# A change to a kernel

A Trainium2 kernel in raw Bass. Each change is traced through the code before it is run; then its result is given, and at the end why.

## The inputs

From the reference program:

~~~python
kernel_name = 'mk_gnn_preln_d4_gnn_r16_60fa2c'
~~~

The reference program's inputs, by name, type and shape:

~~~text
x: float32 [6250, 16]
src: int32 [206250]
dst: int32 [206250]
edge_attr_16: float32 [206250, 16]
edge_attr_8: float32 [206250, 8]
edge_type_90: int32 [206250]
L0_gnn_W1: float32 [16, 32]
L0_gnn_b1: float32 [32]
L0_gnn_W2: float32 [32, 16]
L0_gnn_b2: float32 [16]
L1_gnn_W_msg: float32 [16, 256]
L1_gnn_b_msg: float32 [256]
L1_gnn_W_attn: float32 [16, 256]
L1_gnn_b_attn: float32 [256]
L2_gnn_Ws: float32 [16, 16]
L2_gnn_Wa: float32 [1, 48]
L2_gnn_weight: float32 [30, 16, 16]
L2_gnn_w_comp: float32 [90, 30]
L3_gnn_root_w: float32 [16, 16]
L3_gnn_root_b: float32 [16]
L3_gnn_edge_w: float32 [8, 256]
L3_gnn_edge_b: float32 [256]
~~~

## The kernel

This version passes the check below. Parts that the changes do not touch are left out, as marked.

~~~python
import concourse.bass as bass
from concourse import mybir
from contextlib import ExitStack
N, E, F = 6250, 206250, 16
P = 125
C = E // P
J = N // P
R = 90
NB = 30
D8 = 8
BL = 50
NBL = C // BL
HALF = (NBL - 1) // 2
# ... lines 14 to 20 left out
CH = F * F
ROW = 3 * CH
AR = 35200
KX = 6 * F + 3
TW = F + 1
K9 = D8 + 1
PW = F * K9
BIG = 1e38
FAR = 1.0e6
EPS = 1e-5
# ... lines 31 to 48 stand in the diff
    ALU, ACT, AX = mybir.AluOpType, mybir.ActivationFunctionType, mybir.AxisListType
    X = AX.X
    ctx = ExitStack()
    with ctx:
        def sb(name, shape, dt=f32):
            return ctx.enter_context(nc.sbuf_tensor(name, shape, dt))
        def dram(name, shape, dt=f32):
            return nc.dram_tensor(name, shape, dt).ap()
        sems = {}
        def S(name):
            if name not in sems:
# ... lines 60 to 75 stand in the diff
        h = sb("h", [P, J, F])
# ... lines 77 to 80 left out
        keep = sb("keep", [P, C])
        gate_e = sb("gate_e", [P, C])
# ... lines 83 to 96 left out
        ident = sb("ident", [128, 128])
# ... lines 98 to 102 left out
        small = sb("small", [128, 1060])
# ... lines 104 to 109 left out
        srci = sb("srci", [P, C], i32)
        irel = sb("irel", [P, C], i32)
# ... lines 112 to 118 stand in the diff
        headb = sb("headb", [P, 2 * F])
        arena = sb("arena", [128, AR])
        def ar(a, n):
            return arena[0:P, a:a + n]
        SR = ar(22400, 2 * BL * 2 * F)
        EA = ar(25600, 2 * BL * F)
        def one_hots(L, ats):
            return [ar(at, NG * q * QW // 2).bitcast(bf16).rearrange("p (g c) -> p g c", g=NG)
                    for at, q in zip(ats, CHUNKS[L])]
        def codes(L, ats):
            return [arena[:, at:at + XP[L] * P // 2].bitcast(fp16) for at in ats]
# ... lines 130 to 153 stand in the diff
        XT = arena[0:KX, o:o + 3 * B1 * P // 2].bitcast(bf16).rearrange("p (s c) -> p s c", s=3); o += 3 * B1 * P // 2
        W6 = arena[0:KX, o:o + CH].bitcast(bf16); o += CH
# ... lines 156 to 173 left out
        typi = ar(o, C).bitcast(i32); o += C
# ... lines 175 to 180 left out
        lnum = ar(o, C).bitcast(i32); o += C
        work = ar(o, C).bitcast(i32); o += C
# ... lines 183 to 190 stand in the diff
        XN = ar(8000, J * 48).bitcast(bf16).rearrange("p (j k) -> p j k", k=6 * F)
        NT6 = arena[0:6 * F, 10500:10500 + J * P // 2].bitcast(bf16)
        WR6 = arena[0:6 * F, 13700:13700 + R * TW // 2].bitcast(bf16)
        WRB = arena[0:F, 14500:14500 + 3 * R * TW // 2].bitcast(bf16).rearrange("p (a c) -> p a c", a=3)
        NS = ar(20000, J * 2 * F)
        nodeT = arena[0:F, 22000:22000 + J * P]
        PS = ctx.enter_context(nc.psum_tensor("PS", [128, 4096], f32))
# ... lines 198 to 200 left out
        d_end = dram("d_end", [N, 1], i32)
        d_kr = dram("d_kr", [E, 2])
# ... lines 203 to 208 stand in the diff
        d_nn = dram("d_nn", [N, PW])
        d_run = {k: dram(f"d_run_{k}", [E, WIDTH[k]]) for k in NARROW}
# ... lines 211 to 223 left out
        def blocks(step, half, fori):
            step(0, 0, 0, True)
            step(1, 1, 0, True)
            with fori(1, half) as k:
                step(2 * k, 0, k, False)
                step(2 * k + 1, 1, k, False)
            step(2 * half, 0, half, False)
        def lagged(step, half, fori):
            step(0, 0, 0, True, None)
            step(1, 1, 0, True, (0, 0, 0, True))
            step(2, 0, 1, False, (1, 1, 0, True))
            with fori(1, half - 1) as k:
                step(2 * k + 1, 1, k, False, (2 * k, 0, k, False))
                step(2 * k + 2, 0, k + 1, False, (2 * k + 1, 1, k, False))
            step(2 * half - 1, 1, half - 1, False, (2 * half - 2, 0, half - 1, False))
            step(2 * half, 0, half, False, (2 * half - 1, 1, half - 1, False))
# ... lines 240 to 250 left out
        def _(sp):
# ... lines 252 to 285 left out
            sp.dma_start(nodes(d_end), endpos[:, :]).then_inc(S("d_end"), 16)
# ... lines 287 to 296 stand in the diff
            sp.dma_start(w3[:, 0:PW].rearrange("i (o k) -> i o k", k=K9)[:, :, D8:K9],
                         A["L3_gnn_edge_b"].rearrange("(o i) -> i o", i=F).unsqueeze(2), allow_slow_non_contiguous=True).then_inc(S("l_w3"), 16)
            sp.dma_start(w3[:, PW:PW + F], A["L3_gnn_root_w"]).then_inc(S("l_w3"), 16)
            sp.wait_ge(S("l_w3"), 16 * 10)
            for a in range(LANES):
# ... lines 302 to 315 stand in the diff
                        sp.dma_start(EA[:, s * BL * F:(s + 1) * BL * F],
                                     ea16[:, bass.ds(b * (BL * F), BL * F)]).then_inc(S(f"ea_{s}"), 16)
# ... lines 318 to 335 left out
            for part in range(3):
                sp.dma_start(W6[6 * F + part:6 * F + part + 1, :], W1B[F:F + 1, part, :]).then_inc(S("l_w6"), 16)
            sp.wait_ge(S("wrel"), 1)
            sp.dma_start(d_w.rearrange("a r o -> r a o"), small[0:R, 640:896].rearrange("r (a o) -> r a o", a=F))\
                .then_inc(S("d_w"), 16)
            sp.wait_ge(S("d_w"), 16)
            sp.dma_start(wk[:, :].rearrange("i (r c) -> i r c", c=TW)[:, :, 0:F],
                         d_w.rearrange("a r o -> (a r o)").rearrange("(r i o) -> i r o", i=F, o=F)).then_inc(S("l_wk"), 16)
            sp.wait_ge(S("h_soft"), 1)
            sp.dma_start(nodes(d_feat), flat(h)).then_inc(S("tab_soft"), 16)
            sp.wait_ge(S("x6_0"), 16 * (5 * HALF + 3))
            sp.wait_ge(S("x6_1"), 16 * (5 * HALF + 2))
            def features(b, s):
                sp.dma_start(XT[:, s, :], d_x6[:, bass.ds(b * (B1 * P), B1 * P)]).then_inc(S(f"soft_x{s}"), 16)
# ... lines 350 to 352 left out
            def put(b, s, a, t, n):
                wide_dma(sp, edges_w(d_soft[a])[:, bass.ds(b * (B1 * CH) + t * CH, n * CH)],
                         XS[:, s, a, t:t + n, :].rearrange("p t c -> p (t c)"), f"soft_s{s}")
            def store(b, s, done):
                sp.wait_ge(S("soft_sum"), (B1 - 1) * b + B1 // 2)
                put(b, s, 1, 0, B1 // 2)
                put(b, s, 2, 0, B1 // 2)
                put(b, s, 0, 0, B1)
                sp.wait_ge(S("soft_done"), done)
                put(b, s, 1, B1 // 2, B1 // 2)
                put(b, s, 2, B1 // 2, B1 // 2)
# ... lines 364 to 402 left out
        def _(gp):
# ... lines 404 to 408 left out
            gp.affine_select(out=ident[:, :], in_=ident[:, :], compare_op=ALU.not_equal, fill=1.0,
                             base=0, pattern=[[-1, 128]], channel_multiplier=1).then_inc(S("id"), 1)
# ... lines 411 to 426 left out
            gp.wait_ge(S("d_end"), 16)
            gp.wait_ge(S("l_fd"), 16)
            gather(head_pos[:, :], d_end, first_dst[:, :], "g_head")
            def narrow(L):
# ... lines 431 to 437 stand in the diff
                w = WIDTH[L]
                gp.wait_ge(S("n_r0"), upto(L, "r0", 16 * (HALF + 1)))
                gp.wait_ge(S("n_r1"), upto(L, "r1", 16 * HALF))
# ... lines 441 to 480 left out
        def _(act):
            def store_runs(L):
                w = WIDTH[L]
                run = edges_w(d_run[L])
                return lambda b, s: act.dma_start(run[:, bass.ds(b * (BL * w), BL * w)],
                                                  SR[:, s * BL * w:(s + 1) * BL * w]).then_inc(S(f"n_r{s}"), 16)
            act.wait_ge(S("l_dst"), 32)
            act.dma_start(first_dst[:, :], edges(A["dst"])[:, 0:1], allow_slow_non_contiguous=True).then_inc(S("l_fd"), 16)
# ... lines 489 to 504 stand in the diff
                if not first:
                    act.wait_ge(S("n_run"), upto("nn", "run", b - 1))
                act.activation(E9[:, s, :, 0:D8], EA[:, s * BL * D8:(s + 1) * BL * D8].rearrange("p (t k) -> p t k", k=D8),
                               ACT.Copy).then_inc(S("n_e9"), 1)
# ... lines 509 to 520 left out
            def picked(L):
                store = store_runs(L)
                x6 = L == "conv1"
# ... lines 524 to 530 stand in the diff
                            act.wait_ge(S("n_run"), upto(L, "run", b - 2))
                        put(L, last[0], last[1])
                    if last and x6:
                        for g in (1, 2, 3, 4):
                            x6_out(*last, g)
                    if last:
                        act.wait_ge(S("n_run"), upto(L, "run", last[0] + 1))
                        store(last[0], last[1])
# ... lines 539 to 545 stand in the diff
                    for g in range(5):
# ... lines 547 to 558 stand in the diff
            for n in range((J + 3) // 4):
# ... lines 560 to 594 left out
            for j in range(J):
                for n in range(2):
                    act.wait_ge(S("rel_mm"), 3 * j + n + 1)
                    if j >= 4:
                        act.wait_ge(S(f"rel_t{j % 4}"), 32 * (j // 4))
# ... lines 600 to 606 stand in the diff
                w = min(4, J - 4 * n) * P
                act.activation(nodeT[:, n * 500:n * 500 + w], PS[0:F, (n % 2) * 512:(n % 2) * 512 + w],
                               ACT.Copy).then_inc(S("t3_ev"), 1)
# ... lines 610 to 620 left out
        def _(pe):
            pe.wait_ge(S("cst"), 1)
            pe.wait_ge(S("id"), 2)
            pe.wait_ge(S("l_w"), 16 * 11)
# ... lines 625 to 642 stand in the diff
                      start=True, stop=True).then_inc(S("wrel_p"), 1)
# ... lines 644 to 673 left out
            def pick(L, b, q, start):
                c0, nq = CHUNKS[L][0], NQ[L]
                i = int(q >= c0)
                at = (q - i * c0) * QW
# ... lines 678 to 683 left out
                for n, g in enumerate((0, NG - 1, *range(1, NG - 1))):
                    w = min(LANES, J - g * LANES) * F
                    for part in range(PARTS):
                        ins = pe.matmul(PS[0:w, 2048 + (q % 3) * 512:2048 + (q % 3) * 512 + QW],
                                        TB[:, part, g * LANES * F:g * LANES * F + w], OH[L][i][:, g, at:at + QW],
# ... lines 689 to 695 stand in the diff
                    lanes = MK[L][:, q % 3, t % Q4 * P:(t % Q4 + 1) * P]
# ... lines 697 to 708 stand in the diff
                def step(b, s, k, first, last):
                    for q in range(nq):
                        pick(L, b, q, not last)
                        if q >= 2:
                            sum_lanes(L, b, q - 2, not last)
                        elif last:
# ... lines 715 to 723 stand in the diff
            pe.wait_ge(S("x6_ev"), 5 * NBL)
            carries("conv1", 0)
# ... lines 726 to 734 left out
            for j in range(J):
                at = 2048 + (j // 32) * 512 + (j % 32) * F
# ... lines 737 to 797 left out
            for j in range(J):
                for n in range(3):
# ... lines 800 to 805 left out
                    pe.matmul(PS[0:P, bank:bank + 510], NT6[:, j * P:(j + 1) * P], WR6[:, n * 510:(n + 1) * 510],
# ... lines 807 to 812 stand in the diff
            pe.wait_ge(S("t3_ev"), (J + 3) // 4)
            for n in range((J + 2) // 3):
                if n >= 2:
                    pe.wait_ge(S("nn_ev"), n - 1)
                for j in range(3 * n, min(3 * n + 3, J)):
                    at = 1024 + (n % 2) * 512 + (j % 3) * (PW + F)
# ... lines 819 to 824 left out
        def _(dve):
            v = nc.vector
            count = [0]
            def link(ins):
                count[0] += 1
                ins.then_inc(S("dve"), 1)
                dve.wait_ge(S("dve"), count[0])
            def bc(ap, n):
                return ap.unsqueeze(2).broadcast_to([ap.shape[0], ap.shape[1], n])
            def mid(ap, n):
                return ap.unsqueeze(1).broadcast_to([ap.shape[0], n, ap.shape[1]])
# ... lines 836 to 861 left out
            link(v.tensor_scalar(pnum, pnum, 16, None, ALU.logical_shift_right))
# ... lines 863 to 876 stand in the diff
            link(v.tensor_tensor(w2v, g2v, bc(ncol[:, :], SUB), ALU.is_lt))
# ... lines 878 to 904 left out
            v.tensor_copy(carryT[0:F, 0:P], small[0:F, 17:18].broadcast_to([F, P])).then_inc(S("wa"), 1)
# ... lines 906 to 916 stand in the diff
            v.tensor_copy(small[0:R, 640:640 + F * F], PS[0:R, 2560:2560 + F * F]).then_inc(S("wrel"), 1)
            v.tensor_scalar(diag[:, :], ident[0:P, 0:P], one_run[:, 0:1], None, ALU.mult).then_inc(S("diag"), 1)
# ... lines 919 to 921 left out
            def norm(name, done):
# ... lines 923 to 933 left out
                if done:
                    ins.then_inc(S(done), 1)
# ... lines 936 to 973 stand in the diff
                dve.wait_ge(S("n_tt"), upto(L, "tt", 1))
                link(v.tensor_copy(small[0:w, 920:920 + P], PS[0:w, 3072:3072 + P]))
                v.tensor_tensor_scan(carryT[0:w, 1:P + 1], runT[0:w, :], small[0:w, 920:920 + P], 0.0,
                                     ALU.mult, ALU.add).then_inc(S("n_cs"), 1)
                dve.wait_ge(S("n_cb"), upto(L, "cb", 1))
                dve.wait_ge(S("n_hg"), upto(L, "hg", 16))
                v.tensor_tensor(headb[:, 0:w], headb[:, 0:w], PS[0:P, 3584:3584 + w], ALU.add).then_inc(S("n_merged"), 1)
                dve.wait_ge(S("n_ns"), upto(L, "ns", 16 * J))
                ns = NS[:, 0:J * w].rearrange("p (j c) -> p j c", j=J)
                link(v.tensor_tensor(ns, ns, bc(has[:, :], w), ALU.mult))
                return ns
            def split_edges(b, s, k, first):
# ... lines 986 to 988 left out
                own = S("n_dve")
# ... lines 990 to 1004 left out
                own_link(v.tensor_tensor(r1, a, mid(gv, BL), ALU.mult))
# ... lines 1006 to 1016 stand in the diff
                    for c in range(lo, hi):
                        ins = v.tensor_scalar(OH[L][i][:, c, :], PI[L][s][0:P, at:at + n], lane[0:P, c:c + 1], None, ALU.is_equal)
                    if hi == NG:
                        ins.then_inc(S("n_oh"), 1)
                def mask(b, s, q, start):
                    dve.wait_ge(S("n_acc"), upto(L, "acc", nq * b + q + 1))
                    if q >= 3:
                        dve.wait_ge(S("n_sum"), upto(L, "sum", nq * b + q - 2))
                    elif not start:
                        dve.wait_ge(S("n_sum"), upto(L, "sum", nq * (b - 1) + nq - 2 + (q - nq) % 3))
                    v.scalar_tensor_tensor(MK[L][:, q % 3, :], LI[L][s][:, q * QW:(q + 1) * QW], lane[:, NG:NG + 1],
                                           PS[:, 2048 + (q % 3) * 512:2048 + (q % 3) * 512 + QW],
# ... lines 1029 to 1035 stand in the diff
                            dve.wait_ge(S("n_run"), upto(L, "run", b))
# ... lines 1037 to 1047 stand in the diff
                        dve.wait_ge(S("n_e9"), b + 1)
                    dve.wait_ge(S("n_sum"), upto(L, "sum", nq * b + (TRI * u + TRI - 1) // Q4 + 1))
                    at = (u % 4) * 512
                    v.tensor_tensor(TM[:, u * TRI * PW:(u + 1) * TRI * PW].rearrange("p (t o k) -> p t o k", t=TRI, k=K9),
                                    PS[0:P, at:at + TRI * PW].rearrange("p (t o k) -> p t o k", t=TRI, k=K9),
                                    E9[:, s, NP[L] + u * TRI:NP[L] + (u + 1) * TRI, :].unsqueeze(2).broadcast_to([P, TRI, F, K9]),
# ... lines 1054 to 1068 stand in the diff
                    if L == "nn" and last:
# ... lines 1070 to 1096 left out
                    if L == "conv1":
# ... lines 1098 to 1103 stand in the diff
                link(v.tensor_copy(TB[:, 0, :], h0))
                link(v.tensor_tensor(t1, h0, TB[:, 0, :], ALU.subtract))
                link(v.tensor_copy(TB[:, 1, :], t1))
# ... lines 1107 to 1118 stand in the diff
            norm("ln1", None)
            v.tensor_tensor(h[:, :, :], h[:, :, :], bc(dinv[:, :], F), ALU.mult).then_inc(S("h_conv1"), 1)
            dve.wait_ge(S("h_conv1"), 1)
            dve.wait_ge(S("d_kr"), 32)
            ns = picked("conv1")
# ... lines 1124 to 1131 left out
            ns = picked("conv2")
# ... lines 1133 to 1227 left out
            for part, m in ((HG, 0), (CB, 1)):
                two = part[:, CH:ROW].rearrange("p (a c) -> p a c", a=2)
                link(v.tensor_tensor(two, two, mid(HM[:, m, :], 2), ALU.mult))
            link(v.tensor_tensor(HG[:, CH:ROW], HG[:, CH:ROW], CB[:, CH:ROW], ALU.add))
            v.tensor_copy(HG[:, 0:CH], HM[:, 2, :]).then_inc(S("soft_merged"), 1)
            dve.wait_ge(S("l_wk"), 16)
            for n in range(3):
                v.tensor_copy(WRB[:, n, :], wk[:, :]).then_inc(S("wk_parts"), 1)
                dve.wait_ge(S("wk_parts"), n + 1)
                if n < 2:
# ... lines 1238 to 1260 left out
            for j in range(J):
# ... lines 1262 to 1264 left out
                bank = 1024 + ((3 * j + 2) % 6) * 512
# ... lines 1266 to 1272 stand in the diff
            dve.wait_ge(S("rel_nodes"), 1)
# ... lines 1274 to 1278 left out
            ns = picked("nn")
# ... lines 1280 to 1296 left out
~~~

## The check

Each version is built for the chip and then run in the instruction-level simulator with its race detector on. The run must end, and the outputs must be finite and agree with the reference within bounds. A version can fail by a data race, a semaphore race, a deadlock, NaN or inf, wrong values, a read of memory that it has not written, or a refusal by the build. The simulator fills memory that was never written with NaN and refuses most reads of bytes that still belong to an earlier tile. The race detector takes semaphore waits and drains, with what follows from them, as order. Queue order serves between TensorE's matmuls and transposes, except in the row-tile case below; on another engine it does not order a compute instruction's write after an earlier compute instruction's read, whatever the distance. It also counts as data races, when nothing orders them, two engines on one PSUM bank and 32-partition quadrant, reads included; two matmuls from different row tiles of one tiling mode into one bank and quadrant; and two Pool instructions in which different Q7 cores both read or both write the same 16 partitions, the cores being counted from each operand's start partition. A wait on an engine's compute instruction covers its earlier compute instructions. Most reads of SBUF or PSUM bytes last written under another tensor's name are refused, padding included.

## Change 1, to the kernel above

~~~diff
--- before.py
+++ after.py
@@ -31,18 +31,21 @@
 NARROW = ("conv1", "conv2", "rel", "nn")
 WIDTH = {"conv1": F, "conv2": F, "rel": 2 * F, "nn": F}
 GROW = {"conv1": F, "conv2": F, "rel": TW, "nn": PW}
-PICKED = ("conv1", "conv2", "nn")
+PICKED = NARROW
 ROOTS = ("deg", "ln1", "ln2", "ln3", "ln4")
 PARTS = 3
 LANES = 8
 NG = (J + LANES - 1) // LANES
 Q4 = 4
-CHUNKS = {"conv1": (3, 3), "conv2": (4, 3), "nn": (3, 3)}
+CHUNKS = {"conv1": (3, 3), "conv2": (4, 3), "rel": (3, 3), "nn": (3, 3)}
 NQ = {L: sum(c) for L, c in CHUNKS.items()}
 XP = {L: Q4 * n for L, n in NQ.items()}
 NP = {L: BL - n for L, n in XP.items()}
 TRI = 3
 NTRI = XP["nn"] // TRI
+NPAIR = XP["rel"] // 2
+HC = XP["rel"] // 2
+PUTS = {"conv1": 1, "conv2": 1, "rel": 2, "nn": 0}
 QW = Q4 * P
 def graph_layers(nc, A, out):
     f32, i32, bf16, fp16 = mybir.dt.float32, mybir.dt.int32, mybir.dt.bfloat16, mybir.dt.float16
@@ -60,16 +63,16 @@
                 sems[name] = ctx.enter_context(nc.semaphore(name))
             return sems[name]
         def pooled(L):
-            return NP[L] if L in PICKED else BL
+            return NP[L]
         def total(L, key):
-            pe = int(L in PICKED)
-            nq = NQ[L] if pe else 0
+            nq = NQ[L]
+            codes = 48 if L == "rel" else 32
             return {"g0": 16 * pooled(L) * (HALF + 1), "g1": 16 * pooled(L) * HALF,
                     "r0": 16 * (HALF + 1), "r1": 16 * HALF, "run": NBL, "hg": 16, "hs": 16,
                     "ns": 16 * J, "merged": 1, "tt": 1, "cs": 1, "cb": 1,
-                    "code0": 32 * (HALF + 1) * pe, "code1": 32 * HALF * pe, "tb": pe,
-                    "oh": 2 * NBL * pe, "acc": nq * NBL, "mk": nq * NBL,
-                    "sum": nq * NBL, "put": NBL * pe}[key]
+                    "code0": codes * (HALF + 1), "code1": codes * HALF, "tb": 1,
+                    "oh": 2 * NBL, "acc": nq * NBL, "mk": nq * NBL,
+                    "sum": nq * NBL, "put": PUTS[L] * NBL}[key]
         def upto(L, key, value):
             return value + sum(total(M, key) for M in NARROW[:NARROW.index(L)])
         x = sb("x", [P, J, F])
@@ -112,7 +115,9 @@
         TB = sb("TB", [P, PARTS, J * F], bf16)
         lane = sb("lane", [128, NG + 1])
         lanei = sb("lanei", [128, 2], i32)
-        fold = sb("fold", [128, F])
+        fold = sb("fold", [128, TW])
+        foldt = sb("foldt", [F, 128])
+        wt = sb("wt", [R, PARTS, CH], bf16)
         foldw = sb("foldw", [128, PW])
         w3 = sb("w3", [F, PW + F])
         carryT = sb("carryT", [128, 128])
@@ -130,24 +135,31 @@
         def masks(at):
             return arena[:, at:at + 3 * QW].rearrange("p (s c) -> p s c", s=3)
         GC = ar(0, 2 * BL * F).rearrange("p (s t w) -> p s t w", s=2, t=BL)
-        GR = ar(0, 2 * BL * TW).rearrange("p (s t w) -> p s t w", s=2, t=BL)
+        GR = ar(0, 2 * NP["rel"] * TW).rearrange("p (s t w) -> p s t w", s=2, t=NP["rel"])
+        HW = ar(900, BL * TW).rearrange("p (t w) -> p t w", t=BL)
+        HS = ar(1760, 2 * XP["rel"] * TW).rearrange("p (s t w) -> p s t w", s=2, t=XP["rel"])
+        TR2 = ar(4940, HC * CH)
+        OT = [arena[0:R, at:at + HC * P // 2].bitcast(bf16) for at in (8012, 8762)]
+        TI = [arena[:, at:at + XP["rel"] * P // 2].bitcast(fp16) for at in (30100, 31600)]
         GN = ar(0, 2 * NP["nn"] * PW).rearrange("p (s t w) -> p s t w", s=2, t=NP["nn"])
         GB = {"conv1": GC, "conv2": GC, "rel": GR, "nn": GN}
         X6 = ar(3200, BL * 50).bitcast(bf16).rearrange("p (c k) -> p c k", k=100)
         X6T = arena[0:KX, 6000:6000 + 2 * B1 * P // 2].bitcast(bf16).rearrange("p (s c) -> p s c", s=2)
         r1 = ar(14400, BL * F).rearrange("p (c f) -> p c f", f=F)
         r2 = ar(15200, BL * F).rearrange("p (c f) -> p c f", f=F)
-        V = ar(14400, BL * 2 * F)
+        V = ar(2580, BL * TW)
+        MR = V[:, 0:BL * F].rearrange("p (t c) -> p t c", t=BL)
+        SC2 = V[:, BL * F:BL * TW]
         TM = ar(8988, XP["nn"] * PW)
         MN = ar(12444, BL * F).rearrange("p (t c) -> p t c", t=BL)
         E9 = ar(13244, 2 * BL * K9).rearrange("p (s t k) -> p s t k", s=2, k=K9)
         OH = {"conv1": one_hots("conv1", (7250, 16000)), "conv2": one_hots("conv2", (7250, 16000)),
-              "nn": one_hots("nn", (14144, 27200))}
+              "rel": one_hots("rel", (9520, 14770)), "nn": one_hots("nn", (14144, 27200))}
         PI = {"conv1": codes("conv1", (27200, 28950)), "conv2": codes("conv2", (27200, 28950)),
-              "nn": codes("nn", (19394, 20894))}
+              "rel": codes("rel", (20020, 25600)), "nn": codes("nn", (19394, 20894))}
         LI = {"conv1": codes("conv1", (30700, 32450)), "conv2": codes("conv2", (30700, 32450)),
-              "nn": codes("nn", (24000, 32450))}
-        MK = {"conv1": masks(1600), "conv2": masks(1600), "nn": masks(7488)}
+              "rel": codes("rel", (27100, 28600)), "nn": codes("nn", (24000, 32450))}
+        MK = {"conv1": masks(1600), "conv2": masks(1600), "rel": masks(3440), "nn": masks(7488)}
         o = 0
         XS = ar(o, 3 * B1 * ROW).rearrange("p (s a t c) -> p s a t c", s=3, a=3, t=B1); o += 3 * B1 * ROW
         GH = ar(o, 3 * B1 * F).rearrange("p (s t f) -> p s t f", s=3, t=B1); o += 3 * B1 * F
@@ -183,8 +195,9 @@
         pval = pnum.bitcast(f32)
         lval = lnum.bitcast(f32)
         CQ = 15
-        codeT = arena[0:C // CQ, o:o + CQ * P].bitcast(fp16).rearrange("q (a c) -> q a c", a=2); o += CQ * P
-        assert o <= 25600, o
+        tval = work.bitcast(f32)
+        codeT = arena[0:C // CQ, o:o + 2 * CQ * P].bitcast(fp16).rearrange("q (a c) -> q a c", a=4); o += 2 * CQ * P
+        assert o <= AR, o
         TR = arena[0:P, 0:4 * R * TW].rearrange("p (s c) -> p s c", s=4)
         TP = arena[0:P, 0:J * (PW + F)].rearrange("p (j c) -> p j c", j=J)
         HT32 = arena[0:2 * F, 0:J * P]
@@ -203,6 +216,7 @@
         d_x6 = dram("d_x6", [KX, C * P], bf16)
         d_pick = dram("d_pick", [C * P], fp16)
         d_lane = dram("d_lane", [C * P], fp16)
+        d_type = dram("d_type", [C * P], fp16)
         d_w = dram("d_w", [F, R, F])
         d_soft = [dram(f"d_soft_{a}", [E, CH]) for a in ("max", "den", "num")]
         d_rel = dram("d_rel", [N * R, TW])
@@ -287,10 +301,10 @@
             sp.wait_ge(S("h_conv1"), 1)
             sp.dma_start(nodes(d_h), flat(h)).then_inc(S("tab_conv1"), 16)
             sp.wait_ge(S("d_kr"), 32)
-            sp.wait_ge(S("code_t"), 8)
-            for a, to in enumerate((d_pick, d_lane)):
+            sp.wait_ge(S("code_t"), 12)
+            for a, to in enumerate((d_pick, d_lane, d_type)):
                 sp.dma_start(to.rearrange("(q c) -> q c", c=CQ * P), codeT[:, a, :]).then_inc(S("d_code"), 16)
-            sp.wait_ge(S("d_code"), 32)
+            sp.wait_ge(S("d_code"), 48)
             for k in range(D8):
                 sp.dma_start(w3[:, 0:PW].rearrange("i (o k) -> i o k", k=K9)[:, :, k:k + 1],
                              A["L3_gnn_edge_w"][k, :].rearrange("(o i) -> i o", i=F).unsqueeze(2), allow_slow_non_contiguous=True).then_inc(S("l_w3"), 16)
@@ -302,14 +316,17 @@
                 sp.dma_start(foldw[a * F:(a + 1) * F, :], w3[:, 0:PW]).then_inc(S("l_w3"), 16)
             def narrow(L):
                 def step(b, s, k, first):
-                    if L in PICKED:
-                        if not first:
-                            sp.wait_ge(S("n_mk"), upto(L, "mk", NQ[L] * (b - 1)))
-                        at, n = b * (BL * P) + NP[L] * P, XP[L] * P
-                        sp.dma_start(PI[L][s], d_pick[bass.ds(at, n)].partition_broadcast(128))\
-                            .then_inc(S(f"n_code{s}"), 16)
-                        sp.dma_start(LI[L][s], d_lane[bass.ds(at, n)].partition_broadcast(128))\
-                            .then_inc(S(f"n_code{s}"), 16)
+                    if L == "rel" and not first:
+                        sp.wait_ge(S("n_ot"), 2 * (b - 1))
+                    elif not first:
+                        sp.wait_ge(S("n_mk"), upto(L, "mk", NQ[L] * (b - 1)))
+                    at, n = b * (BL * P) + NP[L] * P, XP[L] * P
+                    if L == "rel":
+                        sp.dma_start(TI[s], d_type[bass.ds(at, n)].partition_broadcast(128)).then_inc(S(f"n_code{s}"), 16)
+                    sp.dma_start(PI[L][s], d_pick[bass.ds(at, n)].partition_broadcast(128))\
+                        .then_inc(S(f"n_code{s}"), 16)
+                    sp.dma_start(LI[L][s], d_lane[bass.ds(at, n)].partition_broadcast(128))\
+                        .then_inc(S(f"n_code{s}"), 16)
                     if L == "conv1":
                         if not first:
                             sp.wait_ge(S("split"), b - 1)
@@ -431,7 +448,9 @@
                 g = GB[L]
                 for b in range(NBL):
                     s = b % 2
-                    if b >= 2:
+                    if b >= 2 and L == "rel":
+                        gp.wait_ge(S("n_gc"), b - 1)
+                    elif b >= 2:
                         gp.wait_ge(S("n_run"), upto(L, "run", b - 1))
                     for t in range(pooled(L)):
                         gather(g[:, s, t, :], d_tab[L], index[L][:, b * BL + t:b * BL + t + 1], f"n_g{s}")
@@ -489,16 +508,29 @@
             def root(name):
                 act.wait_ge(S("root_var"), ROOTS.index(name) + 1)
                 act.activation(st2[:, :], st1[:, :], ACT.Sqrt).then_inc(S("root_std"), 1)
-            for n in range(8):
+            for n in range(12):
                 act.wait_ge(S("code_p"), n // 4 + 1)
                 w = min(4, CQ - 4 * (n % 4)) * P
-                act.activation(codeT[:, n // 4, (n % 4) * QW:(n % 4) * QW + w], PS[0:C // CQ, n * 512:n * 512 + w], ACT.Copy)\
+                at = n % 8 * 512
+                act.activation(codeT[:, n // 4, (n % 4) * QW:(n % 4) * QW + w], PS[0:C // CQ, at:at + w], ACT.Copy)\
                     .then_inc(S("code_t"), 1)
             root("deg")
             root("ln1")
             def put(L, b, s):
                 act.wait_ge(S("n_sum"), upto(L, "sum", NQ[L] * (b + 1)))
                 act.activation(GC[:, s, NP[L]:BL, :], PS[0:P, 3584:3584 + XP[L] * F].rearrange("p (t f) -> p t f", f=F),
+                               ACT.Copy).then_inc(S("n_put"), 1)
+            def pooled_rows(b, s, k, first):
+                act.wait_ge(S(f"n_g{s}"), upto("rel", f"g{s}", 16 * NP["rel"] * (k + 1)))
+                if not (first and s == 0):
+                    act.wait_ge(S("n_run"), upto("rel", "run", b))
+                act.activation(HW[:, 0:NP["rel"], :], GR[:, s], ACT.Copy).then_inc(S("n_gc"), 1)
+            def put_half(b, s, first, c):
+                act.wait_ge(S("n_sum"), upto("rel", "sum", NQ["rel"] * b + CHUNKS["rel"][0] * (c + 1)))
+                if not first:
+                    act.wait_ge(S("n_run"), upto("rel", "run", b - 1))
+                act.activation(HS[:, s, c * HC:(c + 1) * HC, :],
+                               PS[0:P, 3584 + c * HC * TW:3584 + (c + 1) * HC * TW].rearrange("p (t f) -> p t f", f=TW),
                                ACT.Copy).then_inc(S("n_put"), 1)
             def edge_rows(b, s, k, first):
                 act.wait_ge(S(f"ea_{s}"), 16 * (HALF + 1 - s) + 16 * (k + 1))
@@ -524,7 +556,12 @@
                 def step(b, s, k, first, last):
                     if last and x6:
                         x6_out(*last, 0)
-                    if L == "nn":
+                    if L == "rel" and last:
+                        pooled_rows(*last)
+                        put_half(last[0], last[1], last[3], 1)
+                    if L == "rel":
+                        put_half(b, s, first, 0)
+                    elif L == "nn":
                         edge_rows(b, s, k, first)
                     elif last:
                         if not last[3]:
@@ -539,7 +576,10 @@
                 if L == "nn":
                     act.wait_ge(S("n_tb"), upto(L, "tb", 1))
                 lagged(step, HALF, act.Fori)
-                if L != "nn":
+                if L == "rel":
+                    pooled_rows(NBL - 1, 0, HALF, False)
+                    put_half(NBL - 1, 0, False, 1)
+                elif L != "nn":
                     act.wait_ge(S("n_run"), upto(L, "run", NBL - 2))
                     put(L, NBL - 1, 0)
                 if x6:
@@ -547,12 +587,6 @@
                         x6_out(NBL - 1, 0, HALF, False, g)
                 act.wait_ge(S("n_run"), upto(L, "run", NBL))
                 store(NBL - 1, 0)
-            def narrow(L):
-                store = store_runs(L)
-                def step(b, s, k, first):
-                    act.wait_ge(S("n_run"), upto(L, "run", b + 1))
-                    store(b, s)
-                blocks(step, HALF, act.Fori)
             picked("conv1")
             act.wait_ge(S("x6_0"), 16 * (5 * HALF + 3))
             act.wait_ge(S("x6_1"), 16 * (5 * HALF + 2))
@@ -600,7 +634,7 @@
                     bank = 1024 + ((3 * j + n) % 6) * 512
                     act.activation(TR[:, j % 4, n * 510:(n + 1) * 510], PS[0:P, bank:bank + 510], ACT.Copy)\
                         .then_inc(S("rel_act"), 1)
-            narrow("rel")
+            picked("rel")
             root("ln4")
             for n in range((J + 3) // 4):
                 act.wait_ge(S("t3"), n + 1)
@@ -625,18 +659,21 @@
             pe.wait_ge(S("bnd"), 1)
             pe.matmul(PS[0:P, 0:P], ones[0:1, 0:P], small[0:1, 400:400 + P], start=True, stop=True).then_inc(S("bnd_b"), 1)
             pe.wait_ge(S("code"), 1)
-            for n, t in enumerate((pval, lval)):
+            for n, t in enumerate((pval, lval, tval)):
                 cols = t.rearrange("p (q c) -> p c q", c=CQ)
+                if n == 2:
+                    pe.wait_ge(S("code_t"), 4)
                 for c in range(CQ):
-                    at = n * 2048 + (c // 4) * 512 + (c % 4) * P
+                    at = n % 2 * 2048 + (c // 4) * 512 + (c % 4) * P
                     ins = pe.transpose(PS[0:C // CQ, at:at + P], cols[:, c, :], ident[0:P, 0:P])
                 ins.then_inc(S("code_p"), 1)
-            pe.wait_ge(S("code_t"), 8)
+            pe.wait_ge(S("code_t"), 12)
             pe.wait_ge(S("wa"), 1)
             pe.matmul(PS[0:F, 512:515], small[0:F, 0:F], small[0:F, 16:19], start=True, stop=True)
             pe.matmul(PS[0:P, 1024:1024 + F], carryT[0:F, 0:P], small[0:F, 0:F], start=True, stop=True).then_inc(S("gate_v"), 1)
             pe.wait_ge(S("wa"), 2)
-            pe.matmul(PS[0:P, 1536:1536 + F], carryT[0:F, 0:P], small[0:F, 0:F], start=True, stop=True).then_inc(S("gate_v"), 1)
+            pe.matmul(PS[0:P, 1536:1536 + F], carryT[0:F, 0:P], small[0:F, 0:F], start=True, stop=True)
+            pe.matmul(PS[:, 3584:3585], foldt[:, :], small[0:F, 20:21], start=True, stop=True).then_inc(S("gate_v"), 1)
             pe.transpose(PS[0:NB, 2048:2048 + R], small[0:R, 32:32 + NB], ident[0:R, 0:R]).then_inc(S("wct"), 1)
             pe.wait_ge(S("wct_c"), 1)
             pe.matmul(PS[0:R, 2560:2560 + F * F], small[0:NB, 480:480 + R], small[0:NB, 64:64 + F * F],
@@ -689,7 +726,9 @@
                                         start=n == 0 and part == 0, stop=n == NG - 1 and part == PARTS - 1)
                 ins.then_inc(S("n_acc"), 1)
             def sum_lanes(L, b, q, start):
-                if L != "nn" and q == 0 and not start:
+                if L == "rel" and (q == CHUNKS[L][0] or q == 0 and not start):
+                    pe.wait_ge(S("n_put"), upto(L, "put", 2 * b + q // CHUNKS[L][0]))
+                elif L != "nn" and q == 0 and not start:
                     pe.wait_ge(S("n_put"), upto(L, "put", b))
                 pe.wait_ge(S("n_mk"), upto(L, "mk", NQ[L] * b + q + 1))
                 for t in range(q * Q4, q * Q4 + Q4):
@@ -697,12 +736,26 @@
                     if L == "nn":
                         u = t // TRI
                         if t % TRI == 0 and (u >= 4 or not start):
-                            pe.wait_ge(S("n_pr"), NTRI * b + u - 3)
+                            pe.wait_ge(S("n_pr"), NPAIR * NBL + NTRI * b + u - 3)
                         at = (u % 4) * 512 + (t % TRI) * PW
                         ins = pe.matmul(PS[0:P, at:at + PW], lanes, foldw[:, :], start=True, stop=True)
                     else:
-                        ins = pe.matmul(PS[0:P, 3584 + t * F:3584 + (t + 1) * F], lanes, fold[:, :], start=True, stop=True)
+                        w = GROW[L]
+                        ins = pe.matmul(PS[0:P, 3584 + t * w:3584 + (t + 1) * w], lanes, fold[:, 0:w], start=True, stop=True)
                 ins.then_inc(S("n_sum"), 1)
+            def type_weights(b, j, start):
+                c = int(j >= CHUNKS["rel"][0])
+                if j == c * CHUNKS["rel"][0]:
+                    pe.wait_ge(S("n_ot"), 2 * b + c + 1)
+                for u in (2 * j, 2 * j + 1):
+                    if u >= 4 or not start:
+                        pe.wait_ge(S("n_pr"), NPAIR * b + u - 3)
+                    for t in (2 * u, 2 * u + 1):
+                        at = (u % 4) * 512 + t % 2 * CH
+                        for part in range(PARTS):
+                            ins = pe.matmul(PS[0:P, at:at + CH], OT[c][:, (t - c * HC) * P:(t - c * HC + 1) * P], wt[:, part, :],
+                                            start=part == 0, stop=part == PARTS - 1)
+                    ins.then_inc(S("n_w"), 1)
             def picked(L):
                 pe.wait_ge(S("n_tb"), upto(L, "tb", 1))
                 nq = NQ[L]
@@ -715,9 +768,16 @@
                             sum_lanes(L, last[0], nq - 2 + q, last[0] == 0 if isinstance(last[0], int) else False)
                         if L == "conv1" and last and q < 5:
                             split_tr(*last, q)
+                        if L == "rel" and q >= 4:
+                            type_weights(b, q - 4, not last)
+                        elif L == "rel" and last:
+                            type_weights(last[0], q + 2, last[3] and last[1] == 0)
                 lagged(step, HALF, pe.Fori)
                 for q in (nq - 2, nq - 1):
                     sum_lanes(L, NBL - 1, q, False)
+                if L == "rel":
+                    for j in (2, 3, 4, 5):
+                        type_weights(NBL - 1, j, False)
             picked("conv1")
             for g in range(5):
                 split_tr(NBL - 1, 0, HALF, False, g)
@@ -807,6 +867,7 @@
                               start=True, stop=True).then_inc(S("rel_mm"), 1)
             pe.wait_ge(S("rel_act"), 2 * J)
             pe.wait_ge(S("rel_evd"), J)
+            picked("rel")
             carries("rel", 0)
             node_transposes("t3", "h_nn")
             pe.wait_ge(S("l_w3"), 16 * 18)
@@ -863,14 +924,15 @@
             link(v.scalar_tensor_tensor(lnum, pnum, -float(J), srci[:, :], ALU.mult, ALU.add))
             link(v.tensor_scalar(work, lnum, 3, None, ALU.logical_shift_right))
             v.scalar_tensor_tensor(pval, work, 128.0, pnum, ALU.mult, ALU.add)
-            v.scalar_tensor_tensor(lval, work, -float(LANES), lnum, ALU.mult, ALU.add).then_inc(S("code"), 1)
+            link(v.scalar_tensor_tensor(lval, work, -float(LANES), lnum, ALU.mult, ALU.add))
+            v.tensor_copy(tval, typi).then_inc(S("code"), 1)
             dve.wait_ge(S("iota"), 3)
             link(v.tensor_scalar(lanei[:, 1:2], lanei[:, 0:1], 4, None, ALU.logical_shift_right))
             link(v.tensor_copy(lane[:, 0:1], lanei[:, 0:1]))
             for g in range(1, NG):
                 v.tensor_scalar(lane[:, g:g + 1], lane[:, 0:1], 128.0 * g, None, ALU.add)
             v.tensor_copy(lane[:, NG:NG + 1], lanei[:, 1:2])
-            link(v.tensor_reduce(fold[:, :], ident[:, :].rearrange("p (a f) -> p f a", f=F), X, ALU.add))
+            link(v.tensor_reduce(fold[:, 0:F], ident[:, :].rearrange("p (a f) -> p f a", f=F), X, ALU.add))
             dve.wait_ge(S("g_sub"), 16 * J)
             g2v = g2.rearrange("p (j q) -> p j q", j=J)
             w2v = wide[:, 0:J * SUB].rearrange("p (j q) -> p j q", j=J)
@@ -906,11 +968,14 @@
             dve.wait_ge(S("gate_v"), 1)
             gv = small[0:P, 900:900 + F]
             link(v.tensor_copy(gv, PS[0:P, 1024:1024 + F]))
+            v.tensor_copy(small[0:F, 20:21], PS[0:F, 512:513])
+            v.tensor_copy(foldt[:, :].rearrange("f (a b) -> f a b", a=LANES), mid(ident[0:F, 0:F], LANES))
             link(v.tensor_copy(wk[:, :].rearrange("i (r c) -> i r c", c=TW)[:, :, F],
                                PS[0:F, 512:513].broadcast_to([F, R])))
             v.tensor_copy(carryT[0:F, 0:P], small[0:F, 18:19].broadcast_to([F, P])).then_inc(S("wa"), 1)
             dve.wait_ge(S("gate_v"), 2)
             link(v.tensor_copy(gdst[:, :], PS[0:P, 1536:1536 + F]))
+            link(v.tensor_copy(fold[:, F:TW], PS[:, 3584:3585]))
             dve.wait_ge(S("wct"), 1)
             v.tensor_copy(small[0:NB, 480:480 + R], PS[0:NB, 2048:2048 + R]).then_inc(S("wct_c"), 1)
             dve.wait_ge(S("wrel_p"), 1)
@@ -936,38 +1001,6 @@
                     dve.wait_ge(S(done), 1)
                 else:
                     link(ins)
-            def narrow(L):
-                w = WIDTH[L]
-                g = GB[L]
-                r = SR[:, 0:2 * BL * w].rearrange("p (s t c) -> p s t c", s=2, t=BL)
-                m = V[:, 0:BL * F].rearrange("p (t c) -> p t c", t=BL)
-                sc = V[:, BL * F:BL * F + BL]
-                own = S("n_dve")
-                base = 8 * NBL
-                def step(b, s, k, first):
-                    dve.wait_ge(S(f"n_g{s}"), upto(L, f"g{s}", 16 * BL * (k + 1)))
-                    if not first or b > 0:
-                        dve.wait_ge(S("n_run"), upto(L, "run", b))
-                    if not first:
-                        dve.wait_ge(S(f"n_r{s}"), upto(L, f"r{s}", 16 * k))
-                    if L == "rel":
-                        v.tensor_tensor(sc, g[:, s, :, F], gate_e[:, bass.ds(b * BL, BL)], ALU.add).then_inc(own, 1)
-                        dve.wait_ge(own, base + 2 * b + 1)
-                        v.tensor_tensor(m, g[:, s, :, 0:F], bc(sc, F), ALU.mult).then_inc(own, 1)
-                        dve.wait_ge(own, base + 2 * b + 2)
-                    kb = keep[:, bass.ds(b * BL, BL)]
-                    for f in range(w):
-                        if L == "rel" and f >= F:
-                            data = g[:, s, :, f - F]
-                        else:
-                            data = m[:, :, f]
-                        zero_start = first and s == 0
-                        ins = v.tensor_tensor_scan(r[:, s, :, f], kb, data,
-                                                   0.0 if zero_start else r[:, 1 - s, BL - 1:BL, f], ALU.mult, ALU.add)
-                    ins.then_inc(S("n_run"), 1)
-                    dve.wait_ge(S("n_run"), upto(L, "run", b + 1))
-                blocks(step, HALF, dve.Fori)
-                return node_rows(L)
             def node_rows(L):
                 w = WIDTH[L]
                 link(v.memset(carryT[:, 0:1], 0.0))
@@ -1006,11 +1039,12 @@
                 v.tensor_reduce(gate_e[:, bass.ds(b * BL, BL)], r1, X, ALU.add).then_inc(S("split"), 1)
                 dve.wait_ge(S("split"), b + 1)
             def picked(L):
-                r = SR[:, 0:2 * BL * F].rearrange("p (s t c) -> p s t c", s=2, t=BL)
+                w = WIDTH[L]
+                r = SR[:, 0:2 * BL * w].rearrange("p (s t c) -> p s t c", s=2, t=BL)
                 nq = NQ[L]
                 def one_hot(b, s, k, i, lo, hi):
                     if lo == 0 and i == 0:
-                        dve.wait_ge(S(f"n_code{s}"), upto(L, f"code{s}", 32 * (k + 1)))
+                        dve.wait_ge(S(f"n_code{s}"), upto(L, f"code{s}", (48 if L == "rel" else 32) * (k + 1)))
                     if lo == 0 and (not isinstance(b, int) or b > 0):
                         dve.wait_ge(S("n_acc"), upto(L, "acc", nq * (b - 1) + sum(CHUNKS[L][:i + 1])))
                     at, n = sum(CHUNKS[L][:i]) * QW, CHUNKS[L][i] * QW
@@ -1029,7 +1063,7 @@
                                            ALU.is_equal, ALU.mult).then_inc(S("n_mk"), 1)
                 def scans(b, s, k, first, lo, hi):
                     if lo == 0:
-                        if L != "nn":
+                        if L in ("conv1", "conv2"):
                             dve.wait_ge(S(f"n_g{s}"), upto(L, f"g{s}", 16 * NP[L] * (k + 1)))
                             dve.wait_ge(S("n_put"), upto(L, "put", b + 1))
                         if not first or s == 1:
@@ -1037,11 +1071,16 @@
                         if not first:
                             dve.wait_ge(S(f"n_r{s}"), upto(L, f"r{s}", 16 * k))
                     for f in range(lo, hi):
-                        ins = v.tensor_tensor_scan(r[:, s, :, f], keep[:, bass.ds(b * BL, BL)],
-                                                   MN[:, :, f] if L == "nn" else GC[:, s, :, f],
+                        if L == "nn":
+                            data = MN[:, :, f]
+                        elif L == "rel":
+                            data = MR[:, :, f] if f < F else HW[:, :, f - F]
+                        else:
+                            data = GC[:, s, :, f]
+                        ins = v.tensor_tensor_scan(r[:, s, :, f], keep[:, bass.ds(b * BL, BL)], data,
                                                    0.0 if first and s == 0 else r[:, 1 - s, BL - 1:BL, f],
                                                    ALU.mult, ALU.add)
-                    if hi == F:
+                    if hi == w:
                         ins.then_inc(S("n_run"), 1)
                 def product(b, s, u):
                     if u == 0:
@@ -1054,15 +1093,78 @@
                                     ALU.mult).then_inc(S("n_pr"), 1)
                 def messages(b, s, k):
                     n, own = NP[L], S("n_dve")
-                    dve.wait_ge(S("n_pr"), NTRI * (b + 1))
+                    dve.wait_ge(S("n_pr"), NPAIR * NBL + NTRI * (b + 1))
                     v.tensor_reduce(MN[:, n:BL, :], TM.rearrange("p (t o k) -> p t o k", o=F, k=K9), X, ALU.add)
                     dve.wait_ge(S(f"n_g{s}"), upto(L, f"g{s}", 16 * n * (k + 1)))
                     rows = GN[:, s].rearrange("p t (o k) -> p t o k", k=K9)
                     v.tensor_tensor(rows, rows, E9[:, s, 0:n, :].unsqueeze(2).broadcast_to([P, n, F, K9]),
                                     ALU.mult).then_inc(own, 1)
-                    dve.wait_ge(own, 10 * NBL + 2 * b + 1)
+                    dve.wait_ge(own, 12 * NBL + 2 * b + 1)
                     v.tensor_reduce(MN[:, 0:n, :], rows, X, ALU.add).then_inc(own, 1)
-                    dve.wait_ge(own, 10 * NBL + 2 * b + 2)
+                    dve.wait_ge(own, 12 * NBL + 2 * b + 2)
+                def type_hot(b, s, c):
+                    if c or not isinstance(b, int) or b > 0:
+                        dve.wait_ge(S("n_w"), NPAIR * (b - 1) + NPAIR // 2 * (c + 1)) if not isinstance(b, int) or b > 0 else None
+                    v.tensor_scalar(OT[c][:, :], TI[s][0:R, c * HC * P:(c + 1) * HC * P], lane[0:R, 0:1], None, ALU.is_equal)\
+                        .then_inc(S("n_ot"), 1)
+                def relate(b, s, j):
+                    c = int(j >= CHUNKS["rel"][0])
+                    if j == c * CHUNKS["rel"][0]:
+                        dve.wait_ge(S("n_put"), upto(L, "put", 2 * b + c + 1))
+                    for u in (2 * j, 2 * j + 1):
+                        dve.wait_ge(S("n_w"), NPAIR * b + u + 1)
+                        at = (u % 4) * 512
+                        to = (2 * u - c * HC) * CH
+                        v.tensor_tensor(TR2[:, to:to + 2 * CH].rearrange("p (t o i) -> p t o i", t=2, i=F),
+                                        PS[0:P, at:at + 2 * CH].rearrange("p (t o i) -> p t o i", t=2, i=F),
+                                        HS[:, s, 2 * u:2 * u + 2, 0:F].unsqueeze(2).broadcast_to([P, 2, F, F]),
+                                        ALU.mult).then_inc(S("n_pr"), 1)
+                def fold_inputs(b, c):
+                    dve.wait_ge(S("n_pr"), NPAIR * b + NPAIR // 2 * (c + 1))
+                    at = NP["rel"] + c * HC
+                    v.tensor_reduce(HW[:, at:at + HC, 0:F], TR2.rearrange("p (t o i) -> p t o i", o=F, i=F), X, ALU.add)\
+                        .then_inc(S("n_dve"), 1)
+                def gate(b, s):
+                    n, own = NP["rel"], S("n_dve")
+                    dve.wait_ge(S("n_gc"), b + 1)
+                    v.tensor_tensor(SC2[:, 0:n], HW[:, 0:n, F], gate_e[:, bass.ds(b * BL, n)], ALU.add)
+                    v.tensor_tensor(SC2[:, n:BL], HS[:, s, :, F], gate_e[:, bass.ds(b * BL + n, BL - n)], ALU.add).then_inc(own, 1)
+                    dve.wait_ge(own, 8 * NBL + 4 * b + 3)
+                    v.tensor_tensor(MR, HW[:, :, 0:F], bc(SC2, F), ALU.mult).then_inc(own, 1)
+                    dve.wait_ge(own, 8 * NBL + 4 * b + 4)
+                def step_rel(b, s, k, first, last):
+                    final = isinstance(b, int) and b == NBL - 1
+                    mask(b, s, 0, not last)
+                    if last:
+                        type_hot(last[0], last[1], 1)
+                        relate(last[0], last[1], 1)
+                    one_hot(b, s, k, 1, 0, 4)
+                    mask(b, s, 1, not last)
+                    if last:
+                        relate(last[0], last[1], 2)
+                        fold_inputs(last[0], 0)
+                    one_hot(b, s, k, 1, 4, NG)
+                    mask(b, s, 2, not last)
+                    type_hot(b, s, 0)
+                    if last:
+                        relate(last[0], last[1], 3)
+                    if not final:
+                        one_hot(b + 1, 1 - s, k + s, 0, 0, 4)
+                    mask(b, s, 3, not last)
+                    if last:
+                        relate(last[0], last[1], 4)
+                    if not final:
+                        one_hot(b + 1, 1 - s, k + s, 0, 4, NG)
+                    mask(b, s, 4, not last)
+                    if last:
+                        relate(last[0], last[1], 5)
+                        fold_inputs(last[0], 1)
+                        gate(last[0], last[1])
+                        scans(*last, 0, 12)
+                    mask(b, s, 5, not last)
+                    relate(b, s, 0)
+                    if last:
+                        scans(*last, 12, w)
                 def step(b, s, k, first, last):
                     final = isinstance(b, int) and b == NBL - 1
                     mask(b, s, 0, not last)
@@ -1098,6 +1200,14 @@
                         split_edges(b, s, k, first)
                 if L == "nn":
                     link(v.memset(E9, 1.0))
+                if L == "rel":
+                    rest = TR2[0:R, 0:CH]
+                    link(v.tensor_copy(rest.rearrange("r (o i) -> r o i", i=F),
+                                       small[0:R, 640:640 + CH].rearrange("r (i o) -> r o i", o=F)))
+                    for part in range(PARTS):
+                        link(v.tensor_copy(wt[:, part, :], rest))
+                        if part < PARTS - 1:
+                            link(v.tensor_tensor(rest, rest, wt[:, part, :], ALU.subtract))
                 h0 = h[:, :, :].rearrange("p j f -> p (j f)")
                 t1 = tmp[:, :, :].rearrange("p j f -> p (j f)")
                 t2 = tmp2[:, :, :].rearrange("p j f -> p (j f)")
@@ -1107,12 +1217,21 @@
                 link(v.tensor_tensor(t2, t1, TB[:, 1, :], ALU.subtract))
                 v.tensor_copy(TB[:, 2, :], t2).then_inc(S("n_tb"), 1)
                 one_hot(0, 0, 0, 0, 0, NG)
-                lagged(step, HALF, dve.Fori)
+                lagged(step_rel if L == "rel" else step, HALF, dve.Fori)
+                if L == "rel":
+                    type_hot(NBL - 1, 0, 1)
+                    relate(NBL - 1, 0, 1)
+                    relate(NBL - 1, 0, 2)
+                    fold_inputs(NBL - 1, 0)
+                    for j in (3, 4, 5):
+                        relate(NBL - 1, 0, j)
+                    fold_inputs(NBL - 1, 1)
+                    gate(NBL - 1, 0)
                 if L == "nn":
                     for u in range(4, NTRI):
                         product(NBL - 1, 0, u)
                     messages(NBL - 1, 0, HALF)
-                scans(NBL - 1, 0, HALF, False, 0, F)
+                scans(NBL - 1, 0, HALF, False, 0, w)
                 dve.wait_ge(S("n_run"), upto(L, "run", NBL))
                 return node_rows(L)
             dve.wait_ge(S("l_x"), 16)
@@ -1266,7 +1385,7 @@
                 v.tensor_copy(TR[:, j % 4, 1020:1530], PS[0:P, bank:bank + 510]).then_inc(S("rel_evd"), 1)
             for s in range(4):
                 dve.wait_ge(S(f"rel_t{s}"), 32 * ((J - s + 3) // 4))
-            ns = narrow("rel")
+            ns = picked("rel")
             link(v.tensor_tensor(tmp[:, :, :], ns[:, :, F:2 * F], bc(qf[:, :], F), ALU.mult))
             link(v.tensor_tensor(tmp[:, :, :], tmp[:, :, :], ns[:, :, 0:F], ALU.add))
             v.tensor_tensor(x[:, :, :], x[:, :, :], tmp[:, :, :], ALU.add).then_inc(S("rel_nodes"), 1)
~~~

### Trace

**Step 1. The diff, hunk by hunk.**
- Constants: "rel" joins `PICKED` with chunks (3, 3), so NQ=6, XP=24, NP=26, NPAIR=12, HC=12, and 2 puts per block.
- `total`: the code sems count 48 per block for rel, and `put` uses `PUTS`.
- `fold` gains a column. `foldt` and `wt` are new.
- Arena views `GR`, `HW`, `HS`, `TR2`, `OT`, `TI`, `V`, and rel's `OH`/`PI`/`LI`/`MK`.
- `tval` aliases `work`, `codeT` has four slots, and the assert is widened. `d_type` is new.
- SP: three code stores; rel loads `TI`, `PI` and `LI` behind `n_ot`.
- Pool: rel's gathers wait on `n_gc`.
- ACT: 12 code evacuations, `pooled_rows`, `put_half`, and `picked("rel")`.
- PE: a third transpose set in banks 0-3, a matmul to bank 7, `type_weights` in banks 0-3, and `picked("rel")`.
- DVE: `foldt`, the `fold` column and `wt`; `type_hot`, `relate`, `fold_inputs`, `gate` and `step_rel`. `narrow` goes.

**Step 2. Arena.** The words used in rel's blocks are:
- GR 0-884, HW 900-1750, HS 1760-2576, V 2580-3430
- MK 3440-4940, TR2 4940-8012, OT 8012-8762 and 8762-9512
- OH 9520-14770 and 14770-20020, PI 20020-21520 and 25600-27100
- SR 22400-25600, LI 27100-30100, TI 30100-33100

These do not overlap each other, and all of them are under 35200. The SBUF growth is about 2 KiB; the total cannot be formed, because declarations are left out.

**Step 3. Codes.** PE's n=2 transposes rewrite banks 0-3. Could ACT still be reading n=0 there? `pe.wait_ge(S("code_t"), 4)` follows the four evacuations of n=0. ACT's n=8..11 use `at = n % 8 * 512` = 0..1536 and slot 2, and wait for `code_p` 3. SP waits for 12, then for `d_code` 48. `tval` overwrites `work` only after the linked `lval` instruction. Types up to 89 are exact in fp16.

**Step 4. Gate column.** `foldt` repeats the 16x16 identity eight times, so the matmul gives w[p mod 16] on 128 partitions. `small[0:F, 20:21]` and `foldt` are written before the second `wa` increment, for which PE waits. `gate_v` now rides on the later matmul and so covers bank 3 as well. DVE's copy into `fold[:, F:TW]` is linked.

**Step 5. `wt`.** `small[0:R, 640:896]` has layout (i o), and `rest` becomes (o i), matching `fold_inputs`' reduction over i. Each part is linked. `TR2` lies on the old `TR`, whose stores are awaited through `rel_t{s}` before `picked("rel")`. Left-out lines decide whether those `small` columns survive until then.

**Step 6. Bank 7.** The two halves share one bank: 24*17 = 408 columns. Can ACT read while PE writes? At q=3, PE waits for `put` 2b+1; `put_half(b,0)` waits for `n_sum` 6b+3. At q=0 of b+1, PE waits for 2b+2; `put_half(b,1)` waits for 6b+6. The two alternate strictly.

**Step 7. Banks 0-3.** For b=1, u=0, PE waits for `n_pr` ≥ 12+0-3 = 9, which is product u=8 of block 0, the last user of bank 0. For block 0, u=4 waits for 1. `relate` waits for `n_w` 12b+u+1. The two groups of a bank follow each other, so the second `start` clears only a finished group's bits.

**Step 8. Progress.** In step 1, PE's `type_weights(0,2)` needs `n_pr` 1 and 2, which come from `relate(0,0)` at the end of DVE's step 0. `type_weights(0,3)` needs `n_ot` 2, from `type_hot(0,1)` after `mask(1,0)`, whose pick comes earlier on PE. `n_pr` 3 and 4 come from `relate(0,1)`. No cycle shows. `n_dve` counts fold, fold, gate, gate, making 8*33+4b+3 and +4 right; nn's base of 12*33 agrees.

**Step 9. Code slots and gathers.** SP's block b waits for `n_ot` 2(b-1), reached by `type_hot(b-2,1)`, which is issued after every one-hot and mask of b-2. GR slot reuse waits for `n_gc` b-1, the copy of b-2. Both are covered.

**Step 10. TR2 reuse.** TR2 holds only one half, 12*256 words. `relate(b,3)` has c=1, u=6, `to = (12-12)*256 = 0`, so it rewrites the words that `fold_inputs(b,0)` reads. What orders this write after that read? `fold_inputs` ends with `.then_inc(S("n_dve"), 1)` and nothing waits for it there. In step 1, DVE issues `fold_inputs(0,0)`, `one_hot(...4, NG)`, `mask(1,..2)`, `type_hot(1,1,0)` and `relate(0,3)`. The waits between are:
- `mask`: `n_acc` 6+3 and `n_sum` 6. PE's pick of q=2 has only old masks and one-hots as visible inputs, while sum 5 of block 0 needs mask 5 of block 0.
- `type_hot(1,·,0)`: `n_w` 6, from `type_weights(0,2)`, which needed `n_pr` 2.
- `relate(0,3)`: `put` 2, from sum 6 of block 0; then `n_w` 7, from `type_weights(0,3)`, which needed `n_ot` 2 and `n_pr` 3, both issued before the fold.

None descends from the fold or a later DVE instruction by a printed line, though `pick`'s own waits are left out.

**Step 11. The tail settles that reservation.** After the loop the code issues `relate(NBL - 1, 0, 2)`, `fold_inputs(NBL - 1, 0)`, `relate(..., 3)` with nothing between. The last needs `n_put` 66 and `n_w` 12*32+7 = 391. Put 66 needs all sums and `n_run` 32, earlier than the fold. `n_w` 391 needs `n_ot` 66 and `n_pr` 387, which is product u=2. No wait can follow the reduce's completion. DVE queue order does not order a write after an earlier read, so this is a race on TR2 between `tensor_reduce` and `tensor_tensor`.

**Step 12. Remaining places.** `fold_inputs(b,1)` is followed by `gate`, whose `own` wait covers it before the next `relate(·,0)`. `scans(*last, 12, w)` reads `HW[:, :, f - F]`, and the next step's `fold_inputs` writes HW columns 26..37; the printed waits between (`n_w`, `n_pr`, `n_acc`) do not clearly include that `n_run`, so a second hazard of the same kind is likely. ACT's copy into HW does wait for `n_run`.

**Step 13. Weighing.** Layout, counts, PSUM handshakes and arithmetic hold on the printed lines. The unwaited rewrite of TR2 after `fold_inputs(·, 0)` occurs in every block, and in the tail nothing unseen can close it. The forecast is a data race report, first met at block 0's second half.

Verdict before the run: it fails with a data race (chance of passing: 6 in 100).

### Result

The version failed with a data race.

~~~text
RaceCondition: Single-core race (core 0)
WRITE(arena) without proper synchronization with prior op READ(arena) which is DVE instruction #10151, but this WRITE is only synchronized with DVE instructions through #10150.
Prior Instruction I-28360 : DVE TensorReduce wait:S[n_pr]>=6 out=[dt.float32@arena_set+1342:[[35200, 125], [17, 12], [1, 16]]] in=[dt.float32@arena_set+4940:[[35200, 125], [16, 192], [1, 16]]] op=AluOpType.add axis=AxisListType.X  update:S[n_dve]++1
Current Instruction I-28371 : DVE TensorTensor wait:S[n_w]>=7 out=[dt.float32@arena_set+4940:[[35200, 125], [1, 512]]] in=[dt.float32@PS_set+1024:[[4096, 125], [1, 512]], dt.float32@arena_set+1964:[[35200, 125], [17, 2], [0, 16], [1, 16]]] op=AluOpType.mult  update:S[n_pr]++1
~~~

## Trying a fix

Steps 10 and 11 found it: the read is #10151, `fold_inputs(0, 0)` from 4940; the write is `relate(0, 3)`, behind `n_w` 7, and it is synchronized with DVE only through #10150. A wait on the fold's own `n_dve` count must follow it; inside `fold_inputs` it serves loop and tail.

~~~diff
--- before.py
+++ after.py
@@ -1125,4 +1125,5 @@
                     v.tensor_reduce(HW[:, at:at + HC, 0:F], TR2.rearrange("p (t o i) -> p t o i", o=F, i=F), X, ALU.add)\
                         .then_inc(S("n_dve"), 1)
+                    dve.wait_ge(S("n_dve"), 8 * NBL + 4 * b + c + 1)
                 def gate(b, s):
                     n, own = NP["rel"], S("n_dve")
~~~

Each block adds fold, fold, gate, gate to `n_dve`, so the folds are 8*33+4b+1 and +2, and DVE waits only for its own issued instruction: no deadlock. Step 12's suspected HW hazard is closed already, since the fold waits for `n_pr` of products issued after those scans. The main risk is a fault in later blocks or in the nn layer, which the first run never reached; a pass is likelier than not. Chance of passing: 77 in 100.

The patched version gave wrong values.

~~~text
output 0 (6250, 16): relative error 1.124e-01 (under 2e-2 is asked for); farthest at (5093, 15): 10.93307113647461 for 6.374578952789307
~~~

### A second try, on top of the first

The race on TR2 is gone; the wrong values, error 1.124e-01, are a fault it hid. SP stores `small[0:R, 640:896]` into `d_w` in order (a r o), then fills `wk` by reading the same flat words as (r i o). So the table's weight for relation r, row i is the word group with 16*r + i = 90*a + r', not group (r, i) of `small`. The change builds `wt` from `small` directly, so its 24 one-hot rows per block use other weights than the 26 gathered rows. Step 5 checked only the turn to (o i). A repair must give `wt` the flat reading of `d_w`. Loading it into those columns before SP's rel blocks, with a DVE wait, leaves the splitting code as it is and also survives any reuse of the columns by left-out lines.

~~~diff
--- before.py
+++ after.py
@@ -316,4 +316,7 @@
                 sp.dma_start(foldw[a * F:(a + 1) * F, :], w3[:, 0:PW]).then_inc(S("l_w3"), 16)
             def narrow(L):
+                if L == "rel":
+                    sp.dma_start(small[0:R, 640:640 + CH],
+                                 d_w.rearrange("a r o -> (a r o)").rearrange("(r x) -> r x", x=CH)).then_inc(S("l_wt"), 16)
                 def step(b, s, k, first):
                     if L == "rel" and not first:
@@ -1204,4 +1207,5 @@
                 if L == "rel":
                     rest = TR2[0:R, 0:CH]
+                    dve.wait_ge(S("l_wt"), 16)
                     link(v.tensor_copy(rest.rearrange("r (o i) -> r o i", i=F),
                                        small[0:R, 640:640 + CH].rearrange("r (i o) -> r o i", o=F)))
~~~

Row r of the load is 256 consecutive words of `d_w`, the same W(r, i, o) that `wk` holds, so both kinds of rows agree. SP has already waited for the store into `d_w`, and DVE waits for the load before the split. The risk is SP's left-out call of `narrow("rel")`: likely behind the table stores, hence behind earlier users of `small`. One more semaphore is needed. The run ended without a race before, so a pass is likely. Chance of passing: 88 in 100.

The patched version passed the check.

The patched version passes, though it was not run on a chip. The first try's run removed the reported race; the second's right values bear out the weight cause together with that wait, and neither run tested the load alone. The wait cures the race with more order than needed: at c=1 `gate` already has one, and at c=0 it could stand before `relate(b, 3)`. Where SP calls `narrow("rel")`, and "any reuse" of the `small` columns, are guesses at left-out lines.

## Why change 1 failed

Two rules decide. The first comes from the check's description: DVE queue order does not order a write after an earlier read. So a wait on the reduce's `n_dve` increment, or on the increment of a later DVE compute instruction, directly or through another engine, or an explicit DVE drain, has to come before its source is rewritten. Before the change, rel had no TR2, and every step of `narrow` waited for its own product and scan. Whether a chip is harmed by the rewrite stays open: the Trainium skill's Vector engine page measures a stale read after a write, which is another hazard, and describes a drain between operations.

The second comes from the code: `wk` takes the flat words of `d_w` as (r i o), although they were stored as (a r o). The per-relation matrix exists only after that regrouping. Before the change every rel row came from the table made with `wk`, so `small` before the round trip was not used as a matrix for a relation.

The trace in hindsight. Steps 10 and 11 decided the race, and the message settles step 10's doubt about the left-out waits of `pick`. Step 5 is false where it says that `small[0:R, 640:896]` "has layout (i o)": its columns are (a o), and (r, i, o) appears only after the regrouping through `d_w`, so step 13's "arithmetic hold" is false too. Step 12 is false: "a second hazard of the same kind is likely"; `fold_inputs(b, 0)` waits for `n_pr` 12b+6, incremented by DVE's own `relate(b, 2)`, issued after those scans, which covers them. The patched version adds no wait after those scans for HW's sake and passes. Step 5 left the lifetime of the `small` columns to left-out lines; the patched version reloads them.

To carry over. When a scratch buffer is halved and reused within a block, find before each rewrite an explicit drain of the reader's engine or a wait that covers the reader, on its own increment or on that of a later compute instruction of its engine, directly or through another engine, since DVE queue order alone does not order the rewrite in this check. When a new consumer takes a table from an earlier buffer, compare its layout with the regrouping that the old consumer used.
